# Moving the first query projection and a second output projection from the score banks into the PSUM ring, with one common cut for early fills

A Trainium2 kernel in raw Bass, reviewed for correctness before it was run.

## The reference

~~~python
import numpy as np
import jax
import jax.numpy as jnp
def _softmax(x, axis=-1):
    return jax.nn.softmax(x, axis=axis)
def _gelu(x):
    return jax.nn.gelu(x, approximate=True)
def _silu(x):
    return jax.nn.silu(x)
def _sigmoid(x):
    return jax.nn.sigmoid(x)
def _layernorm(x, axis=-1, eps=1e-5):
    m = jnp.mean(x, axis=axis, keepdims=True)
    v = jnp.var(x, axis=axis, keepdims=True)
    return (x - m) / jnp.sqrt(v + eps)
def _scatter_add(tgt, idx, src, axis=0):
    return tgt.at[idx].add(src)
def _segment_sum(src, seg, n):
    return jax.ops.segment_sum(src, seg, n)
kernel_name = 'mk_conv_seq_d1_conv_nchw512_e7c5f2'
def setup_inputs(seed: int = 0):
    np.random.seed(seed)
    _w = jnp.asarray
    def _rec_inputs():
        import jax
        import jax.numpy as jnp
        _gk = jax.random.key(seed)
        x = 7.22e-05 + 1 * jax.random.normal(jax.random.fold_in(_gk, 1), (16, 512, 32, 32), jnp.float32)
        return x
    x = _rec_inputs()
    def _L0_conv_setup():
        import jax, jax.numpy as jnp
        import numpy as np
        B, C, H, W = (16, 512, 32, 32)
        NUM_HEADS = 4
        HEAD_SIZE = C // NUM_HEADS
        EPS = 1e-05
        def _attention_block(x, gn_weight, gn_bias, qkv_w, qkv_b, out_w, out_b):
            b, c, h, w = x.shape
            mean = jnp.mean(x, axis=(1, 2, 3), keepdims=True)
            var = jnp.var(x, axis=(1, 2, 3), keepdims=True)
            y = (x - mean) / jnp.sqrt(var + EPS)
            y = y * gn_weight[None, :, None, None] + gn_bias[None, :, None, None]
            s = h * w
            y = y.reshape(b, c, s).transpose(0, 2, 1)
            qkv = y @ qkv_w.T + qkv_b
            q, k, v = jnp.split(qkv, 3, axis=-1)
            def heads(t):
                return t.reshape(b, s, NUM_HEADS, HEAD_SIZE).transpose(0, 2, 1, 3)
            q, k, v = (heads(q), heads(k), heads(v))
            scale = 1.0 / jnp.sqrt(jnp.float32(HEAD_SIZE))
            attn = jnp.einsum('bhqd,bhkd->bhqk', q, k) * scale
            attn = jax.nn.softmax(attn, axis=-1)
            o = jnp.einsum('bhqk,bhkd->bhqd', attn, v)
            o = o.transpose(0, 2, 1, 3).reshape(b, s, c)
            o = o @ out_w.T + out_b
            o = o.transpose(0, 2, 1).reshape(b, c, h, w)
            return x + o
        key = jax.random.key(seed)
        k1, k2, k3 = jax.random.split(key, 3)
        x = jax.random.normal(k1, (B, C, H, W), dtype=jnp.float32)
        qkv_w = jax.random.normal(k2, (3 * C, C), dtype=jnp.float32) * (1.0 / np.sqrt(C))
        qkv_b = jnp.zeros((3 * C,), dtype=jnp.float32)
        out_w = jax.random.normal(k3, (C, C), dtype=jnp.float32) * (1.0 / np.sqrt(C))
        out_b = jnp.zeros((C,), dtype=jnp.float32)
        gn_weight = jnp.ones((C,), dtype=jnp.float32)
        gn_bias = jnp.zeros((C,), dtype=jnp.float32)
        return {'x': x, 'gn_weight': gn_weight, 'gn_bias': gn_bias, 'qkv_w': qkv_w, 'qkv_b': qkv_b, 'out_w': out_w, 'out_b': out_b}
    _L0_conv_all = _L0_conv_setup()
    _L0_conv_in = {k: v for k, v in _L0_conv_all.items() if k in ('gn_weight', 'gn_bias', 'qkv_w', 'qkv_b', 'out_w', 'out_b', )}
    del _L0_conv_all
    return {
        "x": x,
        "L0_conv_gn_weight": _L0_conv_in["gn_weight"],
        "L0_conv_gn_bias": _L0_conv_in["gn_bias"],
        "L0_conv_qkv_w": _L0_conv_in["qkv_w"],
        "L0_conv_qkv_b": _L0_conv_in["qkv_b"],
        "L0_conv_out_w": _L0_conv_in["out_w"],
        "L0_conv_out_b": _L0_conv_in["out_b"],
    }
def reference(x, L0_conv_gn_weight, L0_conv_gn_bias, L0_conv_qkv_w, L0_conv_qkv_b, L0_conv_out_w, L0_conv_out_b):
    import jax
    import jax.numpy as jnp
    def _L0_conv_ref(x, gn_weight, gn_bias, qkv_w, qkv_b, out_w, out_b):
        import jax, jax.numpy as jnp
        import numpy as np
        B, C, H, W = (16, 512, 32, 32)
        NUM_HEADS = 4
        HEAD_SIZE = C // NUM_HEADS
        EPS = 1e-05
        def _attention_block(x, gn_weight, gn_bias, qkv_w, qkv_b, out_w, out_b):
            b, c, h, w = x.shape
            mean = jnp.mean(x, axis=(1, 2, 3), keepdims=True)
            var = jnp.var(x, axis=(1, 2, 3), keepdims=True)
            y = (x - mean) / jnp.sqrt(var + EPS)
            y = y * gn_weight[None, :, None, None] + gn_bias[None, :, None, None]
            s = h * w
            y = y.reshape(b, c, s).transpose(0, 2, 1)
            qkv = y @ qkv_w.T + qkv_b
            q, k, v = jnp.split(qkv, 3, axis=-1)
            def heads(t):
                return t.reshape(b, s, NUM_HEADS, HEAD_SIZE).transpose(0, 2, 1, 3)
            q, k, v = (heads(q), heads(k), heads(v))
            scale = 1.0 / jnp.sqrt(jnp.float32(HEAD_SIZE))
            attn = jnp.einsum('bhqd,bhkd->bhqk', q, k) * scale
            attn = jax.nn.softmax(attn, axis=-1)
            o = jnp.einsum('bhqk,bhkd->bhqd', attn, v)
            o = o.transpose(0, 2, 1, 3).reshape(b, s, c)
            o = o @ out_w.T + out_b
            o = o.transpose(0, 2, 1).reshape(b, c, h, w)
            return x + o
        return _attention_block(x, gn_weight, gn_bias, qkv_w, qkv_b, out_w, out_b)
    def _gn(v, G=32, eps=1e-5):
        B_, C_, H_, W_ = v.shape
        g = v.reshape(B_, G, C_ // G, H_, W_)
        m = jnp.mean(g, axis=(2, 3, 4), keepdims=True)
        s = jnp.var(g, axis=(2, 3, 4), keepdims=True)
        return ((g - m) / jnp.sqrt(s + eps)).reshape(v.shape)
    def _ln_c(v, eps=1e-6):
        m = jnp.mean(v, axis=1, keepdims=True)
        s = jnp.var(v, axis=1, keepdims=True)
        return (v - m) / jnp.sqrt(s + eps)
    def _ln_t(v, eps=1e-5):
        m = jnp.mean(v, axis=-1, keepdims=True)
        s = jnp.var(v, axis=-1, keepdims=True)
        return (v - m) / jnp.sqrt(s + eps)
    def _to_tokens(v):
        B_, C_, H_, W_ = v.shape
        return v.reshape(B_, C_, H_ * W_).transpose(0, 2, 1)
    def _from_tokens(t, like):
        B_, C_, H_, W_ = like.shape
        return t.transpose(0, 2, 1).reshape(B_, C_, H_, W_)
    x = _L0_conv_ref(x, L0_conv_gn_weight, L0_conv_gn_bias, L0_conv_qkv_w, L0_conv_qkv_b, L0_conv_out_w, L0_conv_out_b)
    return x
_drawn_inputs = setup_inputs
def setup_inputs(seed=0):
    import zlib
    import numpy as np
    out = dict(_drawn_inputs(seed))
    spreads = {'L0_conv_gn_weight': (1.0, 0.2),
     'L0_conv_gn_bias': (0.0, 0.1),
     'L0_conv_qkv_b': (0.0, 0.1),
     'L0_conv_out_b': (0.0, 0.1)}
    factors = {}
    for name, (base, spread) in spreads.items():
        noise = np.random.default_rng([zlib.crc32(name.encode()), seed]).standard_normal(out[name].shape)
        drawn = base * np.exp(spread * noise) if base else spread * noise
        out[name] = jnp.asarray(drawn.astype(out[name].dtype))
    for name, factor in factors.items():
        out[name] = (out[name] * factor).astype(out[name].dtype)
    return out
~~~

## The kernel before

This version passed the check below.

~~~python
from contextlib import ExitStack
import concourse.bass as bass
from concourse import mybir
F32 = mybir.dt.float32
F32R = mybir.dt.float32r
ALU = mybir.AluOpType
ACT = mybir.ActivationFunctionType
AX_X = mybir.AxisListType.X
P = 128
BATCHES, C, S = 16, 512, 1024
HEADS = 4
D = C // HEADS
CC = C // P
KEYS = S // P
HALF = 512
TILES = HALF // P
LAST = TILES - 1
FIRST = 2 * P
UNITS = 2 * HEADS
EPS = 1e-5
Q, K, V = 0, 1, 2
RING = 3
HI_SLOTS = 4
BN = 6
GAMMA, BETA, QKV_B, OUT_B = 0, CC, 2 * CC, 2 * CC + 3 * HEADS
VECTORS = OUT_B + CC
def fills(u, last):
    h, half = divmod(u, 2)
    if half == 0:
        after = [("mean", 0, 0)] if u == 4 and not last else []
        return [("vt", h, 1), ("turn_v", h, 0)], ("q", h, 1), [("turn_v", h, 1)], after
    if h < HEADS - 1:
        after = [("variance", 0, 0)] if u == 5 and not last else []
        return [("vt", h + 1, 0), ("q", h + 1, 0)], ("k", h + 1, 0), [], after
    project = [("project", 0, m) for m in range(CC)]
    if last:
        return project[:-1], project[-1], [], []
    return project + [("vt", 0, 0), ("q", 0, 0)], ("k", 0, 0), [], []
def in_ring(step):
    kind, h, n = step
    return kind in ("vt", "turned") or (kind, n) in (("turn_v", 0), ("project", 0)) or (
        kind == "q" and n == 0 and h > 0)
def split_in_two(step):
    return step[0] in ("q", "k", "turn_v", "turned")
def score_banks(step):
    kind, _, n = step
    if kind == "k":
        return 0, 1
    if kind == "q":
        return (0,) if n == 1 else (3,)
    return {"turn_v": (1,), "mean": (2,), "variance": (3,), "project": (n - 1,)}[kind]
class Tally:
    def __init__(self):
        self.ring = self.ring_hi = self.bank = self.bank_hi = 0
    def add(self, step):
        if in_ring(step):
            self.ring += 1
            self.ring_hi += split_in_two(step)
        else:
            self.bank += 1
            self.bank_hi += split_in_two(step)
def results(u, last):
    before, slipped, beside, after = fills(u, last)
    turned = [("turned", 0, c) for c in range(KEYS)]
    early = turned[:RING] + beside + turned[RING:KEYS // 2]
    return before + early + [slipped] + turned[KEYS // 2:-2] + after + turned[-2:]
PASSES = 3
def cut(unit):
    return CC * PASSES // 2 + (unit < UNITS - 1)
NO_LAST_HEAD = (HEADS - 1) * PASSES
def slip(step):
    return PASSES if step[0] == "k" else 2 * PASSES
TAIL = [("project", 1, m) for m in range(CC)]
HEAD_START = [("mean", 0, 0), ("variance", 0, 0), ("k", 0, 0), ("q", 0, 0), ("vt", 0, 0)]
START, BATCH = Tally(), Tally()
for _step in HEAD_START:
    START.add(_step)
for _u in range(UNITS):
    for _step in results(_u, False):
        BATCH.add(_step)
for _step in TAIL:
    BATCH.add(_step)
assert BATCH.ring % RING == 0
def attention_program(nc, x, w_qkv, w_out, vectors, out):
    ctx = ExitStack()
    with ctx:
        def sb(name, shape, dt=F32):
            return ctx.enter_context(nc.sbuf_tensor(name, shape, dt))
        def ps(name, shape):
            return ctx.enter_context(nc.psum_tensor(name, shape, F32))
        def sem(name):
            return ctx.enter_context(nc.semaphore(name))
        w_hi = sb("w_hi", [P, HEADS, 3, CC, D], F32R)
        w_lo = sb("w_lo", [P, HEADS, 3, CC, D], F32R)
        wo_hi = sb("wo_hi", [P, HEADS, C], F32R)
        wo_lo = sb("wo_lo", [P, HEADS, C], F32R)
        x_in = sb("x_in", [P, CC, S])
        y_hi = sb("y_hi", [P, CC, S], F32R)
        y_lo = sb("y_lo", [P, CC, S], F32R)
        q_hi = sb("q_hi", [P, HALF], F32R)
        q_lo = sb("q_lo", [P, HALF], F32R)
        k_hi = sb("k_hi", [P, S], F32R)
        k_lo = sb("k_lo", [P, S], F32R)
        vt = sb("vt", [P, S])
        v_hi = sb("v_hi", [P, KEYS, D], F32R)
        v_lo = sb("v_lo", [P, KEYS, D], F32R)
        probs = sb("probs", [P, TILES, S])
        turned_hi = sb("turned_hi", [P, HI_SLOTS, HALF], F32R)
        turned_lo = sb("turned_lo", [P, RING, HALF], F32R)
        o_hi = sb("o_hi", [P, HEADS, S], F32R)
        o_lo = sb("o_lo", [P, HEADS, S], F32R)
        rows = sb("rows", [P, CC, HALF])
        vec = sb("vec", [P, VECTORS])
        ident = sb("ident", [P, P])
        average = sb("average", [P, P])
        minus_half = sb("minus_half", [P, 1])
        bn = sb("bn", [P, 2 * CC, BN])
        part = sb("part", [P, 2])
        neg_mean = sb("neg_mean", [P, 1])
        offset = sb("offset", [P, 1])
        spread = sb("spread", [P, 1])
        variance = sb("variance", [P, 1])
        rstd = sb("rstd", [P, 1])
        gain = sb("gain", [P, CC])
        neg_max = sb("neg_max", [P, TILES])
        row_sum = sb("row_sum", [P, TILES])
        row_scale = sb("row_scale", [P, TILES])
        bank = ps("bank", [P, 4, HALF])
        ring = ps("ring", [P, RING, HALF])
        attended = ps("attended", [P, HALF])
        stage = probs[:, :, :].rearrange("p (s t) n -> p s (t n)", s=2)
        PIECE = 3 * CC * D
        staged = [stage[:, h % 2, 0:PIECE] for h in range(HEADS)]
        staged.append(rows[:, :, :].rearrange("p m n -> p (m n)"))
        vec_loaded = sem("vec_loaded")
        stage_loaded = [sem(f"stage_loaded{i}") for i in range(HEADS + 1)]
        x_loaded = [sem(f"x_loaded{i}") for i in range(CC)]
        rows_loaded = [sem(f"rows_loaded{i}") for i in range(CC)]
        rows_stored = [sem(f"rows_stored{i}") for i in range(CC)]
        constants_set = sem("constants_set")
        ident_cleared = sem("ident_cleared")
        q_bias_scaled = sem("q_bias_scaled")
        weight_scaled = sem("weight_scaled")
        weight_hi = sem("weight_hi")
        weight_split_dve = sem("weight_split_dve")
        weight_split_pool = sem("weight_split_pool")
        bn_done = sem("bn_done")
        part_ready = sem("part_ready")
        offset_ready = sem("offset_ready")
        spread_ready = sem("spread_ready")
        rstd_ready = sem("rstd_ready")
        gain_ready = sem("gain_ready")
        normalised = sem("normalised")
        y_hi_ready = sem("y_hi_ready")
        y_ready = sem("y_ready")
        scores_ready = sem("scores_ready")
        max_ready = sem("max_ready")
        exp_ready = sem("exp_ready")
        scale_ready = sem("scale_ready")
        probs_ready = sem("probs_ready")
        last_probs_ready = sem("last_probs_ready")
        ring_ready = sem("ring_ready")
        ring_hi = sem("ring_hi")
        ring_free = sem("ring_free")
        bank_ready = sem("bank_ready")
        bank_hi = sem("bank_hi")
        bank_free = sem("bank_free")
        attend_done = sem("attend_done")
        o_hi_ready = sem("o_hi_ready")
        attended_free = sem("attended_free")
        rows_ready = sem("rows_ready")
        dve_turn = sem("dve_turn")
        pool_turn = sem("pool_turn")
        pieces = [(w_hi[:, h, :, :, :].rearrange("p a c d -> p (a c d)"),
                   w_lo[:, h, :, :, :].rearrange("p a c d -> p (a c d)")) for h in range(HEADS)]
        pieces.append((wo_hi[:, :, :].rearrange("p h n -> p (h n)"),
                       wo_lo[:, :, :].rearrange("p h n -> p (h n)")))
        QUERY = CC * D
        SCALE = float(D) ** -0.5
        DVE_PIECES, POOL_PIECES = (0, 1, 2), (3, HEADS)
        def hi_written(i):
            return 2 * HEADS + 1 if i == HEADS else 2 * (i + 1)
        def bias(step):
            kind, h, n = step
            at = {"q": QKV_B + Q * HEADS + h, "k": QKV_B + K * HEADS + h,
                  "vt": QKV_B + V * HEADS + h, "project": OUT_B + n}[kind]
            return vec[:, at:at + 1]
        def psum_of(step, n):
            if in_ring(step):
                return ring[:, n.ring % RING, :]
            banks = score_banks(step)
            if len(banks) == 2:
                return bank[:, 0:2, :].rearrange("p b n -> p (b n)")
            return bank[:, banks[0], :]
        def pair_of(step):
            kind, h, n = step
            if kind == "q":
                return q_hi[:, :], q_lo[:, :]
            if kind == "k":
                return k_hi[:, :], k_lo[:, :]
            if kind == "turn_v":
                a = n * KEYS // 2
                return tuple(v[:, a:a + KEYS // 2, :].rearrange("p c d -> p (c d)") for v in (v_hi, v_lo))
            return turned_hi[:, n % HI_SLOTS, :], turned_lo[:, n % RING, :]
        def x_of(b, m, half):
            return x[b, m * P:(m + 1) * P, half * HALF:(half + 1) * HALF]
        block = ctx.enter_context(nc.Block())
        @block.sync
        def _(sp):
            for c in range(CC):
                sp.dma_start(x_in[:, c, :], x[0, c * P:(c + 1) * P, :]).then_inc(x_loaded[c], 16)
            for i in range(HEADS):
                if i >= 2:
                    sp.wait_ge(weight_split_dve, i - 1)
                sp.dma_start(staged[i], w_qkv[:, i, :]).then_inc(stage_loaded[i], 16)
            sp.dma_start(staged[HEADS], w_out).then_inc(stage_loaded[HEADS], 16)
            sp.wait_ge(weight_split_pool, len(POOL_PIECES))
            for m in range(CC):
                sp.dma_start(rows[:, m, :], x_of(0, m, 0)).then_inc(rows_loaded[m], 16)
            def batch(b, last):
                if not last:
                    sp.wait_ge(y_ready, CC * (b + 1))
                    for c in range(CC):
                        sp.dma_start(x_in[:, c, :], x[b + 1, c * P:(c + 1) * P, :]).then_inc(x_loaded[c], 16)
                for half in range(2):
                    for m in range(CC):
                        sp.wait_ge(rows_ready, 2 * CC * b + CC * half + m + 1)
                        sp.dma_start(out[b, m * P:(m + 1) * P, half * HALF:(half + 1) * HALF],
                                     rows[:, m, :]).then_inc(rows_stored[m], 16)
                    if half == 1 and last:
                        continue
                    for m in range(CC):
                        sp.wait_ge(rows_stored[m], 32 * b + 16 * half + 16)
                        sp.dma_start(rows[:, m, :], x_of(b + half, m, 1 - half)).then_inc(rows_loaded[m], 16)
            with sp.Fori(0, BATCHES - 1) as b:
                batch(b, False)
            batch(BATCHES - 1, True)
            for m in range(CC):
                sp.wait_ge(rows_stored[m], 32 * BATCHES)
        @block.gpsimd
        def _(pool):
            pool.memset(ident[:, :], 0.0).then_inc(ident_cleared, 1)
            pool.memset(average[:, :], 1.0 / P).then_inc(constants_set, 1)
            pool.memset(minus_half[:, :], -0.5).then_inc(constants_set, 1)
            pool.wait_ge(ident_cleared, 1)
            pool.affine_select(out=ident[:, :], in_=ident[:, :], compare_op=ALU.not_equal, fill=1.0, base=0,
                               pattern=[[-1, P]], channel_multiplier=1).then_inc(constants_set, 1)
            def hold(semaphore, value):
                pool.wait_ge(semaphore, value)
                pool.sem_inc(pool_turn, 1)
            def normalise(b, variance_at):
                pool.wait_ge(bank_free, variance_at)
                pool.tensor_tensor(rstd[:, :], variance[:, :], minus_half[:, :], ALU.pow).then_inc(rstd_ready, 1)
                pool.wait_ge(rstd_ready, b + 1)
                pool.tensor_tensor(gain[:, :], vec[:, GAMMA:GAMMA + CC], rstd[:, 0:1].broadcast_to([P, CC]),
                                   ALU.mult).then_inc(gain_ready, 1)
                hold(gain_ready, b + 1)
                for c in range(CC):
                    pool.tensor_scalar(x_in[:, c, :], x_in[:, c, :], neg_mean[:, 0:1], gain[:, c:c + 1],
                                       ALU.add, ALU.mult).then_inc(normalised, 1)
            def scale_rows(unit):
                for t in range(LAST):
                    hold(scale_ready, TILES * unit + t + 1)
                    pool.tensor_scalar(probs[:, t, :], probs[:, t, :], row_scale[:, t:t + 1], 1.0,
                                       ALU.mult, ALU.mult).then_inc(probs_ready, 1)
            pool.wait_ge(constants_set, 3)
            pool.wait_ge(vec_loaded, 16)
            normalise(0, 2)
            for i in POOL_PIECES:
                pool.wait_ge(weight_hi, hi_written(i))
                pool.tensor_tensor(pieces[i][1], staged[i], pieces[i][0].bitcast(F32),
                                   ALU.subtract).then_inc(weight_split_pool, 1)
            scale_rows(0)
            def batch(b, last):
                n = Tally()
                for u in range(UNITS):
                    for step in results(u, last):
                        n.add(step)
                        if step[0] == "variance":
                            variance_at = START.bank + BATCH.bank * b + n.bank
                    if u == 5 and not last:
                        normalise(b + 1, variance_at)
                    if u < UNITS - 1 or not last:
                        scale_rows(UNITS * b + u + 1)
            with pool.Fori(0, BATCHES - 1) as b:
                batch(b, False)
            batch(BATCHES - 1, True)
        @block.scalar
        def _(act):
            act.dma_start(vec[:, :], vectors).then_inc(vec_loaded, 16)
            def weights(i):
                act.wait_ge(stage_loaded[i], 16)
                hi = pieces[i][0]
                if i == HEADS:
                    act.activation(hi, staged[i], ACT.Copy).then_inc(weight_hi, 1)
                    return
                act.activation(staged[i][:, 0:QUERY], staged[i][:, 0:QUERY], ACT.Copy,
                               scale=SCALE).then_inc(weight_scaled, 1)
                act.activation(hi[:, QUERY:PIECE], staged[i][:, QUERY:PIECE], ACT.Copy).then_inc(weight_hi, 1)
                act.wait_ge(weight_scaled, i + 1)
                act.activation(hi[:, 0:QUERY], staged[i][:, 0:QUERY], ACT.Copy).then_inc(weight_hi, 1)
            def y_parts(b):
                for c in range(CC):
                    act.wait_ge(normalised, CC * b + c + 1)
                    act.activation(y_hi[:, c, :], x_in[:, c, :], ACT.Identity,
                                   bias=vec[:, BETA + c:BETA + c + 1]).then_inc(y_hi_ready, 1)
            def hi_part(step, b, n):
                if in_ring(step):
                    act.wait_ge(ring_ready, START.ring + BATCH.ring * b + n.ring + 1)
                    done = ring_hi
                else:
                    act.wait_ge(bank_ready, START.bank + BATCH.bank * b + n.bank + 1)
                    done = bank_hi
                if step[0] in ("q", "k"):
                    act.activation(pair_of(step)[0], psum(step, n), ACT.Identity, bias=bias(step)).then_inc(done, 1)
                else:
                    act.activation(pair_of(step)[0], psum(step, n), ACT.Copy).then_inc(done, 1)
            def psum(step, n):
                n.ring += START.ring
                where = psum_of(step, n)
                n.ring -= START.ring
                return where
            def exponentials(unit, turned=None):
                for t in range(TILES):
                    if turned is not None and t == 0:
                        act.wait_ge(ring_ready, turned)
                    act.wait_ge(max_ready, TILES * unit + t + 1)
                    s = 2 * (t % 2)
                    act.activation(probs[:, t, :], bank[:, s:s + 2, :].rearrange("p b n -> p (b n)"), ACT.Exp,
                                   bias=neg_max[:, t:t + 1], accum_out=row_sum[:, t:t + 1]).then_inc(exp_ready, 1)
            weights(0)
            weights(1)
            y_parts(0)
            for i in range(2, HEADS + 1):
                weights(i)
            act.wait_ge(q_bias_scaled, 1)
            before = Tally()
            for step in HEAD_START:
                if split_in_two(step):
                    act.wait_ge(bank_ready, before.bank + 1)
                    act.activation(pair_of(step)[0], psum_of(step, before), ACT.Identity,
                                   bias=bias(step)).then_inc(bank_hi, 1)
                before.add(step)
            act.wait_ge(weight_split_dve, len(DVE_PIECES))
            act.wait_ge(weight_split_pool, 1)
            exponentials(0)
            def batch(b, last):
                n = Tally()
                for u in range(UNITS):
                    h, half = divmod(u, 2)
                    if u == UNITS - 1 and not last:
                        y_parts(b + 1)
                    for step in results(u, last):
                        if step[0] == "turned" and step[2] >= HI_SLOTS:
                            act.wait_ge(attend_done, KEYS * (UNITS * b + u) + step[2] - HI_SLOTS + 1)
                        if split_in_two(step):
                            hi_part(step, b, n)
                        n.add(step)
                    act.wait_ge(attend_done, KEYS * (UNITS * b + u + 1))
                    act.activation(o_hi[:, h, half * HALF:(half + 1) * HALF], attended[:, :],
                                   ACT.Copy).then_inc(o_hi_ready, 1)
                    if u < UNITS - 1 or not last:
                        exponentials(UNITS * b + u + 1, START.ring + BATCH.ring * b + n.ring)
            with act.Fori(0, BATCHES - 1) as b:
                batch(b, False)
            batch(BATCHES - 1, True)
        @block.vector
        def _(dve):
            def weights(i):
                dve.wait_ge(weight_hi, hi_written(i))
                dve.tensor_tensor(pieces[i][1], staged[i], pieces[i][0].bitcast(F32),
                                  ALU.subtract).then_inc(weight_split_dve, 1)
            def partition_statistics(b):
                for c in range(CC):
                    dve.wait_ge(x_loaded[c], 16 * b + 16)
                    for half in range(2):
                        dve.bn_stats(bn[:, 2 * c + half, :],
                                     x_in[:, c, half * HALF:(half + 1) * HALF]).then_inc(bn_done, 1)
                dve.wait_ge(bn_done, 2 * CC * (b + 1))
                dve.sem_inc(dve_turn, 1)
                dve.bn_aggr(part[:, :], bn[:, :, :].rearrange("p a s -> p (a s)")).then_inc(part_ready, 1)
            def whole_mean(b, psum, ready_at):
                dve.wait_ge(bank_ready, ready_at)
                dve.tensor_scalar(neg_mean[:, :], psum[:, 0:1], -1.0, None, ALU.mult).then_inc(bank_free, 1)
                dve.wait_ge(bank_free, ready_at)
                dve.tensor_tensor(offset[:, :], part[:, 0:1], neg_mean[:, :], ALU.add).then_inc(offset_ready, 1)
                dve.wait_ge(offset_ready, b + 1)
                dve.scalar_tensor_tensor(spread[:, :], offset[:, :], offset[:, 0:1], part[:, 1:2], ALU.mult,
                                         ALU.add).then_inc(spread_ready, 1)
            def whole_variance(psum, ready_at):
                dve.wait_ge(bank_ready, ready_at)
                dve.tensor_scalar(variance[:, :], psum[:, 0:1], EPS, None, ALU.add).then_inc(bank_free, 1)
            def y_parts(b):
                for c in range(CC):
                    dve.wait_ge(y_hi_ready, CC * b + c + 1)
                    dve.scalar_tensor_tensor(y_lo[:, c, :], x_in[:, c, :], vec[:, BETA + c:BETA + c + 1],
                                             y_hi[:, c, :].bitcast(F32), ALU.add, ALU.subtract).then_inc(y_ready, 1)
            def softmax(unit, first_result=lambda: None, while_filling=lambda: None):
                def maximum(t):
                    dve.wait_ge(scores_ready, TILES * unit + t + 1)
                    s = 2 * (t % 2)
                    dve.tensor_reduce(neg_max[:, t:t + 1], bank[:, s:s + 2, :].rearrange("p b n -> p (b n)"),
                                      AX_X, ALU.max, negate=True).then_inc(max_ready, 1)
                def inverse(t):
                    dve.wait_ge(exp_ready, TILES * unit + t + 1)
                    dve.reciprocal(row_scale[:, t:t + 1], row_sum[:, t:t + 1]).then_inc(scale_ready, 1)
                for t in range(TILES):
                    maximum(t)
                    if t == 1:
                        inverse(0)
                        while_filling()
                        inverse(1)
                inverse(2)
                first_result()
                inverse(LAST)
                dve.wait_ge(scale_ready, TILES * (unit + 1))
                for a, z in ((0, FIRST), (FIRST, S)):
                    dve.tensor_scalar(probs[:, LAST, a:z], probs[:, LAST, a:z], row_scale[:, LAST:TILES], None,
                                      ALU.mult).then_inc(last_probs_ready, 1)
            def finish(step, b, n, start=START):
                kind, h, m = step
                ring_at = start.ring + BATCH.ring * b + n.ring + 1
                bank_at = start.bank + BATCH.bank * b + n.bank + 1
                at_start = Tally()
                at_start.ring = start.ring + n.ring
                psum = psum_of(step, at_start)
                free = ring_free if in_ring(step) else bank_free
                if kind == "mean":
                    whole_mean(b + (start is START), psum, bank_at)
                elif kind == "variance":
                    whole_variance(psum, bank_at)
                elif split_in_two(step):
                    hi, lo = pair_of(step)
                    if in_ring(step):
                        dve.wait_ge(ring_hi, BATCH.ring_hi * b + n.ring_hi + 1)
                    else:
                        dve.wait_ge(bank_hi, start.bank_hi + BATCH.bank_hi * b + n.bank_hi + 1)
                    if kind in ("q", "k"):
                        dve.scalar_tensor_tensor(lo, psum, bias(step), hi.bitcast(F32), ALU.add,
                                                 ALU.subtract).then_inc(free, 1)
                    else:
                        dve.tensor_tensor(lo, psum, hi.bitcast(F32), ALU.subtract).then_inc(free, 1)
                elif kind == "vt":
                    dve.wait_ge(ring_ready, ring_at)
                    dve.tensor_scalar(vt[:, m * HALF:(m + 1) * HALF], psum, bias(step), None,
                                      ALU.add).then_inc(free, 1)
                else:
                    if in_ring(step):
                        dve.wait_ge(ring_ready, ring_at)
                    else:
                        dve.wait_ge(bank_ready, bank_at)
                    dve.wait_ge(rows_loaded[m], 32 * b + 16 * h + 16)
                    dve.scalar_tensor_tensor(rows[:, m, :], psum, bias(step), rows[:, m, :], ALU.add,
                                             ALU.add).then_inc(rows_ready, 1)
                    dve.wait_ge(rows_ready, 2 * CC * b + CC * h + m + 1)
                    dve.sem_inc(free, 1)
            dve.wait_ge(vec_loaded, 16)
            dve.tensor_scalar(vec[:, QKV_B:QKV_B + HEADS], vec[:, QKV_B:QKV_B + HEADS], SCALE, None,
                              ALU.mult).then_inc(q_bias_scaled, 1)
            dve.memset(offset[:, :], 0.0).then_inc(attended_free, 1)
            partition_statistics(0)
            before = Tally()
            def take_first(step):
                finish(step, 0, before, Tally())
                before.add(step)
            for step in HEAD_START[:2]:
                take_first(step)
            weights(0)
            weights(1)
            y_parts(0)
            weights(2)
            for step in HEAD_START[2:-1]:
                take_first(step)
            softmax(0, while_filling=lambda: take_first(HEAD_START[-1]))
            def batch(b, last):
                n = Tally()
                def take(step):
                    finish(step, b, n)
                    n.add(step)
                for u in range(UNITS):
                    h, half = divmod(u, 2)
                    if u == 3 and not last:
                        partition_statistics(b + 1)
                    if u == UNITS - 1 and not last:
                        y_parts(b + 1)
                    for step in results(u, last)[1 if u > 0 else 0:]:
                        if step[0] == "turned" and step[2] >= RING:
                            dve.wait_ge(attend_done, KEYS * (UNITS * b + u) + step[2] - RING + 1)
                        take(step)
                    dve.wait_ge(o_hi_ready, UNITS * b + u + 1)
                    at = slice(half * HALF, (half + 1) * HALF)
                    dve.tensor_tensor(o_lo[:, h, at], attended[:, :], o_hi[:, h, at].bitcast(F32),
                                      ALU.subtract).then_inc(attended_free, 1)
                    first = results(u + 1, last)[0] if u < UNITS - 1 else TAIL[0]
                    if u < UNITS - 1 or not last:
                        softmax(UNITS * b + u + 1, lambda: take(first))
                for step in TAIL[0 if last else 1:]:
                    take(step)
            with dve.Fori(0, BATCHES - 1) as b:
                batch(b, False)
            batch(BATCHES - 1, True)
        @block.tensor
        def _(pe):
            def product(psum, a, z, stationary, moving, contractions, begin=0, end=None):
                last = PASSES * contractions - 1
                for m in range(begin, last + 1 if end is None else end):
                    i, which = divmod(m, PASSES)
                    s_hi, s_lo = stationary(i)
                    m_hi, m_lo = moving(i)
                    left, right = ((s_hi, m_hi), (s_hi, m_lo), (s_lo, m_hi))[which]
                    done = nc.tensor.matmul(psum[:, a:z], left, right, start=(m == 0), stop=(m == last))
                return done
            def project_y(psum, h, which, half, begin=0, end=None):
                at = slice(half * HALF, (half + 1) * HALF)
                return product(psum, 0, HALF, lambda c: (w_hi[:, h, which, c, :], w_lo[:, h, which, c, :]),
                               lambda c: (y_hi[:, c, at], y_lo[:, c, at]), CC, begin, end)
            def run(step, psum, begin=0, end=CC * PASSES):
                kind, h, n = step
                if kind == "q":
                    return project_y(psum, h, Q, n, begin, end)
                if kind == "vt":
                    return project_y(psum, h, V, n, begin, end)
                if kind == "k":
                    project_y(bank[:, 0, :], h, K, 0, begin, end)
                    return project_y(bank[:, 1, :], h, K, 1, begin, end)
                if kind == "turn_v":
                    for i in range(KEYS // 2):
                        c = n * (KEYS // 2) + i
                        done = nc.tensor.transpose(psum[:, i * P:(i + 1) * P], vt[:, c * P:(c + 1) * P], ident[:, :])
                    return done
                if kind == "mean":
                    return nc.tensor.matmul(psum[:, 0:1], average[:, :], part[:, 0:1], start=True, stop=True)
                if kind == "variance":
                    return nc.tensor.matmul(psum[:, 0:1], average[:, :], spread[:, :], start=True, stop=True)
                at = slice(h * HALF, (h + 1) * HALF)
                return product(psum, 0, HALF,
                               lambda c: (wo_hi[:, c, n * P:(n + 1) * P], wo_lo[:, c, n * P:(n + 1) * P]),
                               lambda c: (o_hi[:, c, at], o_lo[:, c, at]), CC, begin, end)
            def score_tile(t):
                s = 2 * (t % 2)
                tile = slice(t * P, (t + 1) * P)
                for half in range(2):
                    at = slice(half * HALF, (half + 1) * HALF)
                    done = product(bank[:, s + half, :], 0, HALF, lambda i: (q_hi[:, tile], q_lo[:, tile]),
                                   lambda i: (k_hi[:, at], k_lo[:, at]), 1)
                return done
            def scores(free_at, unit, begin_fill=lambda: None):
                pe.wait_ge(bank_free, free_at)
                for t in range(TILES):
                    if t == 2:
                        begin_fill()
                    if t >= 2:
                        pe.wait_ge(exp_ready, TILES * unit + t - 1)
                    score_tile(t).then_inc(scores_ready, 1)
            pe.wait_ge(constants_set, 3)
            before = Tally()
            for step in HEAD_START[:-1]:
                begin = 0
                if step[0] == "mean":
                    pe.wait_ge(part_ready, 1)
                elif step[0] == "variance":
                    pe.wait_ge(spread_ready, 1)
                elif step[0] == "k":
                    pe.wait_ge(weight_split_dve, 1)
                    for c in range(CC - 1):
                        pe.wait_ge(y_ready, c + 1)
                        run(step, psum_of(step, before), PASSES * c, PASSES * (c + 1))
                    pe.wait_ge(y_ready, CC)
                    begin = PASSES * (CC - 1)
                elif step[0] == "q":
                    pe.wait_ge(bank_free, 2)
                run(step, psum_of(step, before), begin).then_inc(bank_ready, 1)
                before.add(step)
            step = HEAD_START[-1]
            cut_at = (CC - 1) * PASSES
            run(step, psum_of(step, before), 0, cut_at)
            scores(START.bank, 0, lambda: run(step, psum_of(step, before), cut_at).then_inc(ring_ready, 1))
            pe.wait_ge(weight_split_dve, len(DVE_PIECES))
            pe.wait_ge(weight_split_pool, len(POOL_PIECES) - 1)
            def batch(b, last):
                n = Tally()
                def ring_bank():
                    pe.wait_ge(ring_free, BATCH.ring * b + START.ring + max(n.ring + 1 - RING, 0))
                    return ring[:, (START.ring + n.ring) % RING, :]
                def fill(step, unit, begin=0, end=CC * PASSES):
                    kind, h, m = step
                    if begin == 0:
                        if in_ring(step):
                            ring_bank()
                        elif min(score_banks(step)) < 2:
                            pe.wait_ge(exp_ready, TILES * unit + TILES - 1)
                        else:
                            pe.wait_ge(exp_ready, TILES * unit + TILES)
                        if kind == "q" and m == 1 and h == 0:
                            pe.wait_ge(bank_free, START.bank + BATCH.bank * b + n.bank)
                        if kind == "k" and h == 0:
                            pe.wait_ge(bank_free, START.bank + BATCH.bank * b + n.bank - 1)
                        if kind == "turn_v" and m == 1:
                            pe.wait_ge(ring_free, START.ring + BATCH.ring * b + n.ring - 1)
                        if kind == "vt" and h == 0 and m == 0:
                            pe.wait_ge(y_ready, CC * (b + 2))
                        if kind == "mean":
                            pe.wait_ge(part_ready, b + 2)
                        if kind == "variance":
                            pe.wait_ge(spread_ready, b + 2)
                        if kind == "project" and m == 0 and not isinstance(b, int):
                            pe.wait_ge(weight_split_pool, len(POOL_PIECES))
                    if kind == "project" and m == 0 and begin == (NO_LAST_HEAD if last and h == 1 else 0):
                        pe.wait_ge(attended_free, UNITS * b + (UNITS if h == 0 else UNITS + 1))
                    at_start = Tally()
                    at_start.ring = START.ring + n.ring
                    done = run(step, psum_of(step, at_start), begin, end)
                    if end == CC * PASSES:
                        done.then_inc(ring_ready if in_ring(step) else bank_ready, 1)
                        n.add(step)
                def turn(c):
                    where = ring_bank()
                    if c == FIRST // P:
                        pe.wait_ge(last_probs_ready, 2 * unit + 2)
                    for t in range(TILES):
                        done = nc.tensor.transpose(where[:, t * P:(t + 1) * P], probs[:, t, c * P:(c + 1) * P],
                                                   ident[:, :])
                    done.then_inc(ring_ready, 1)
                    n.add(("turned", 0, c))
                def turn_first(unit):
                    wheres, counts = [], []
                    for c in range(2):
                        wheres.append(ring_bank())
                        n.add(("turned", 0, c))
                        counts.append(START.ring + BATCH.ring * b + n.ring)
                    pe.wait_ge(probs_ready, LAST * (unit + 1))
                    for t in range(TILES):
                        if t == LAST:
                            pe.wait_ge(last_probs_ready, 2 * unit + 1)
                        for c in range(2):
                            done = nc.tensor.transpose(wheres[c][:, t * P:(t + 1) * P],
                                                       probs[:, t, c * P:(c + 1) * P], ident[:, :])
                            if t == LAST:
                                done.then_inc(ring_ready, 1)
                    return counts
                def attend(c, turned_at):
                    pe.wait_ge(ring_free, turned_at)
                    product(attended, 0, HALF, lambda i: (v_hi[:, i, :], v_lo[:, i, :]),
                            lambda i: (turned_hi[:, i % HI_SLOTS, :], turned_lo[:, i % RING, :]), KEYS, PASSES * c,
                            PASSES * (c + 1)).then_inc(attend_done, 1)
                for u in range(UNITS):
                    unit = UNITS * b + u
                    before, slipped, beside, after = fills(u, last)
                    for i, step in enumerate(before):
                        fill(step, unit, cut(u) if i == 0 and u > 0 else 0)
                    fill(slipped, unit, 0, CC * PASSES - slip(slipped))
                    for step in beside:
                        fill(step, unit)
                        v_at = START.bank + BATCH.bank * b + n.bank
                    turned_at = turn_first(unit)
                    def turn_next():
                        turn(len(turned_at))
                        turned_at.append(START.ring + BATCH.ring * b + n.ring)
                    fill(slipped, unit, CC * PASSES - slip(slipped))
                    for step in after:
                        fill(step, unit)
                    turn_next()
                    pe.wait_ge(attended_free, unit + 1)
                    for c in range(KEYS):
                        if len(turned_at) < KEYS:
                            turn_next()
                        if c == KEYS // 2 and u % 2 == 0:
                            pe.wait_ge(bank_free, v_at)
                        attend(c, turned_at[c])
                    if u < UNITS - 1:
                        first = fills(u + 1, last)[0][0]
                    else:
                        first = TAIL[0]
                    if u < UNITS - 1 or not last:
                        scores(START.bank + BATCH.bank * b + n.bank, unit + 1,
                               lambda: fill(first, unit + 1, 0, cut(u + 1)))
                if last:
                    fill(TAIL[0], UNITS * b + UNITS - 1, 0, NO_LAST_HEAD)
                for i, step in enumerate(TAIL):
                    fill(step, UNITS * b + (UNITS - 1 if last else UNITS),
                         0 if i > 0 else NO_LAST_HEAD if last else cut(UNITS))
            with pe.Fori(0, BATCHES - 1) as b:
                batch(b, False)
            batch(BATCHES - 1, True)
def kernel(x, L0_conv_gn_weight, L0_conv_gn_bias, L0_conv_qkv_w, L0_conv_qkv_b, L0_conv_out_w, L0_conv_out_b):
    import numpy as np
    from concourse import bacc
    from concourse.bass_utils import run_bass_kernel_spmd
    def columns(v):
        return np.asarray(v).reshape(-1, P).T
    x = np.asarray(x)
    arrays = {
        "x_dram": np.ascontiguousarray(x.reshape(BATCHES, C, S)),
        "w_qkv_dram": np.ascontiguousarray(
            np.asarray(L0_conv_qkv_w).reshape(3, HEADS, D, CC, P).transpose(4, 1, 0, 3, 2).reshape(P, HEADS, 3 * CC * D)),
        "w_out_dram": np.ascontiguousarray(
            np.asarray(L0_conv_out_w).reshape(C, HEADS, D).transpose(2, 1, 0).reshape(P, HEADS * C)),
        "vectors_dram": np.ascontiguousarray(np.concatenate(
            [columns(L0_conv_gn_weight), columns(L0_conv_gn_bias), columns(L0_conv_qkv_b), columns(L0_conv_out_b)], axis=1)),
    }
    nc = bacc.Bacc("TRN2", target_bir_lowering=False, num_devices=1)
    args = [nc.dram_tensor(name, a.shape, F32, kind="ExternalInput").ap() for name, a in arrays.items()]
    out = nc.dram_tensor("out_dram", (BATCHES, C, S), F32, kind="ExternalOutput").ap()
    attention_program(nc, *args, out)
    r = run_bass_kernel_spmd(nc, [arrays], core_ids=[0])
    return r.results[0]["out_dram"].reshape(x.shape)
~~~

## The change

The change takes `q(0,0)` and `project(·,1)` out of the four score banks and puts them in the three-bank ring, so that every `q` with `n == 0` is handled alike and the output projections occupy only banks 0 and 1. Banks 2 and 3 are left to the scores and the two statistics. With the steps uniform, the fill begun between score tiles can be cut at one constant, `CUT`. The start-up code, the tallies and the `ring_hi` base are adjusted for a `q` that now arrives through the ring.

~~~diff
--- before.py
+++ after.py
@@ -37,19 +37,16 @@
         return project[:-1], project[-1], [], []
     return project + [("vt", 0, 0), ("q", 0, 0)], ("k", 0, 0), [], []
 def in_ring(step):
     kind, h, n = step
-    return kind in ("vt", "turned") or (kind, n) in (("turn_v", 0), ("project", 0)) or (
-        kind == "q" and n == 0 and h > 0)
+    return kind in ("vt", "turned") or (kind, n) in (("turn_v", 0), ("q", 0), ("project", 0), ("project", 1))
 def split_in_two(step):
     return step[0] in ("q", "k", "turn_v", "turned")
 def score_banks(step):
     kind, _, n = step
     if kind == "k":
         return 0, 1
-    if kind == "q":
-        return (0,) if n == 1 else (3,)
-    return {"turn_v": (1,), "mean": (2,), "variance": (3,), "project": (n - 1,)}[kind]
+    return {"q": (0,), "turn_v": (1,), "mean": (2,), "variance": (3,), "project": (n - 2,)}[kind]
 class Tally:
     def __init__(self):
         self.ring = self.ring_hi = self.bank = self.bank_hi = 0
     def add(self, step):
@@ -64,10 +61,9 @@
     turned = [("turned", 0, c) for c in range(KEYS)]
     early = turned[:RING] + beside + turned[RING:KEYS // 2]
     return before + early + [slipped] + turned[KEYS // 2:-2] + after + turned[-2:]
 PASSES = 3
-def cut(unit):
-    return CC * PASSES // 2 + (unit < UNITS - 1)
+CUT = CC * PASSES // 2 + 1
 NO_LAST_HEAD = (HEADS - 1) * PASSES
 def slip(step):
     return PASSES if step[0] == "k" else 2 * PASSES
 TAIL = [("project", 1, m) for m in range(CC)]
@@ -336,11 +332,14 @@
             act.wait_ge(q_bias_scaled, 1)
             before = Tally()
             for step in HEAD_START:
                 if split_in_two(step):
-                    act.wait_ge(bank_ready, before.bank + 1)
+                    if in_ring(step):
+                        act.wait_ge(ring_ready, before.ring + 1)
+                    else:
+                        act.wait_ge(bank_ready, before.bank + 1)
                     act.activation(pair_of(step)[0], psum_of(step, before), ACT.Identity,
-                                   bias=bias(step)).then_inc(bank_hi, 1)
+                                   bias=bias(step)).then_inc(ring_hi if in_ring(step) else bank_hi, 1)
                 before.add(step)
             act.wait_ge(weight_split_dve, len(DVE_PIECES))
             act.wait_ge(weight_split_pool, 1)
             exponentials(0)
@@ -431,9 +430,9 @@
                     whole_variance(psum, bank_at)
                 elif split_in_two(step):
                     hi, lo = pair_of(step)
                     if in_ring(step):
-                        dve.wait_ge(ring_hi, BATCH.ring_hi * b + n.ring_hi + 1)
+                        dve.wait_ge(ring_hi, start.ring_hi + BATCH.ring_hi * b + n.ring_hi + 1)
                     else:
                         dve.wait_ge(bank_hi, start.bank_hi + BATCH.bank_hi * b + n.bank_hi + 1)
                     if kind in ("q", "k"):
                         dve.scalar_tensor_tensor(lo, psum, bias(step), hi.bitcast(F32), ALU.add,
@@ -566,15 +565,14 @@
                         pe.wait_ge(y_ready, c + 1)
                         run(step, psum_of(step, before), PASSES * c, PASSES * (c + 1))
                     pe.wait_ge(y_ready, CC)
                     begin = PASSES * (CC - 1)
-                elif step[0] == "q":
-                    pe.wait_ge(bank_free, 2)
-                run(step, psum_of(step, before), begin).then_inc(bank_ready, 1)
+                run(step, psum_of(step, before), begin).then_inc(ring_ready if in_ring(step) else bank_ready, 1)
                 before.add(step)
             step = HEAD_START[-1]
             cut_at = (CC - 1) * PASSES
             run(step, psum_of(step, before), 0, cut_at)
+            pe.wait_ge(ring_free, before.ring)
             scores(START.bank, 0, lambda: run(step, psum_of(step, before), cut_at).then_inc(ring_ready, 1))
             pe.wait_ge(weight_split_dve, len(DVE_PIECES))
             pe.wait_ge(weight_split_pool, len(POOL_PIECES) - 1)
             def batch(b, last):
@@ -646,9 +644,9 @@
                 for u in range(UNITS):
                     unit = UNITS * b + u
                     before, slipped, beside, after = fills(u, last)
                     for i, step in enumerate(before):
-                        fill(step, unit, cut(u) if i == 0 and u > 0 else 0)
+                        fill(step, unit, CUT if i == 0 and u > 0 else 0)
                     fill(slipped, unit, 0, CC * PASSES - slip(slipped))
                     for step in beside:
                         fill(step, unit)
                         v_at = START.bank + BATCH.bank * b + n.bank
@@ -672,14 +670,14 @@
                     else:
                         first = TAIL[0]
                     if u < UNITS - 1 or not last:
                         scores(START.bank + BATCH.bank * b + n.bank, unit + 1,
-                               lambda: fill(first, unit + 1, 0, cut(u + 1)))
+                               lambda: fill(first, unit + 1, 0, CUT))
                 if last:
                     fill(TAIL[0], UNITS * b + UNITS - 1, 0, NO_LAST_HEAD)
                 for i, step in enumerate(TAIL):
                     fill(step, UNITS * b + (UNITS - 1 if last else UNITS),
-                         0 if i > 0 else NO_LAST_HEAD if last else cut(UNITS))
+                         0 if i > 0 else NO_LAST_HEAD if last else CUT)
             with pe.Fori(0, BATCHES - 1) as b:
                 batch(b, False)
             batch(BATCHES - 1, True)
 def kernel(x, L0_conv_gn_weight, L0_conv_gn_bias, L0_conv_qkv_w, L0_conv_qkv_b, L0_conv_out_w, L0_conv_out_b):
~~~

## The check

The check is the build for the chip, then a run in the instruction-level simulator with its race detector on. The run must end, and the outputs must be finite and agree with the reference within bounds. The ways it can end:

A. it passes
B. a data race: two accesses to the same memory (SBUF, PSUM or DRAM) that nothing orders, a PSUM bank conflict among them
C. a semaphore race: a wait that different increments can meet, or an increment or clear that is not ordered with a wait and can change what the wait sees
D. deadlock or hang: instructions wait on each other for ever, whether the build finds the cycle, the simulator stops, or the run times out
E. NaN or inf turns up in an output or on the way
F. wrong values: finite, but they differ from the reference by more than the check allows
G. a read of memory that was never written or still holds another tile's data, or an access out of bounds
H. the build refuses the kernel: no space, an operand or instruction that the hardware rules do not allow, or a check of the builder such as low-precision accumulation
I. the chip stops the program with an error

## The review, before the run

**Counts.**
- START is now ring 2, ring_hi 1, bank 3, bank_hi 1.
- Ring results per batch are seven units of 10, then 12 for unit 7, then 2 for TAIL. That gives 84, a multiple of 3, so the assert holds and slots repeat from trip to trip.
- Bank results per batch are 2, 1, 2, 1, 3, 2, 2, 3 and 2 for TAIL, which is 18.

**Start-up: safe.**
- `q` goes to ring slot 0 and `vt` to slot 1.
- ACT waits `ring_ready` 1 and increments `ring_hi`. DVE waits `start.ring_hi + … + 1`, which is 1 here and has base 1 in the batches.
- `pe.wait_ge(ring_free, before.ring)` waits for 1, so `q_lo` is written before unit 0's scores.
- `bank_free` 3 covers mean, variance and `k`. The dropped `bank_free` 2 wait protected bank 3, which `q` no longer uses.

**Ring reuse: safe.** `ring_bank` waits for the result three places back. For the first results of a batch it waits for everything earlier, which also orders `vt(0,0)` before its transposes.

**`q(0,0)` before the next scores: safe.** `bank_free` no longer covers it. Every `attend` waits on `ring_free` for a turned block that follows `q` in the ring, and all eight run before `scores`.

**`CUT` = 7: safe.** The early part and the resumption use the same constant. The projection's `attended_free` wait still precedes its first pass.

**TAIL: safe.** In a looped batch, banks 0 and 1 wait for `exp_ready` of tile 2. The next batch's `q(0,1)` waits for all earlier `bank_free`. In the last batch, the waits in `attend` cover `project(0,2)` and `project(0,3)`.

**Deadlock.** DVE takes results in the order in which PE produces them within ring and bank. Inside the batches, the row loads wait on earlier stores. No cycle found.

**Least trusted: unit 7 of a looped batch, where `k(0,0)` takes banks 0 and 1.** The guard in `fill` is unchanged:

`if kind == "k" and h == 0: pe.wait_ge(bank_free, START.bank + BATCH.bank * b + n.bank - 1)`

Before the change, the bank results ahead of `k` were `project` 1, 2, 3 in banks 0, 1, 2 and then `q(0,0)` in bank 3. The `- 1` excused only `q(0,0)`, whose bank `k` does not touch. At b = 0 the wait was 4 + 17 − 1 = 20, so all the projections had been read.

Now the bank results ahead of `k` are `project(0,2)` in bank 0 and `project(0,3)` in bank 1. Units 0 to 6 leave `n.bank` at 13, and these two make it 15. The wait is 3 + 15 − 1 = 17. That is the release of `project(0,2)`; `project(0,3)` is number 18. The last bank result is now one that `k` overwrites.

The first portion of `k` runs `project_y(bank[:, 0, :], …)` and then `project_y(bank[:, 1, :], …)` for passes 0 to 8. PE therefore writes bank 1 while DVE may still be reading it in `dve.scalar_tensor_tensor(rows[:, m, :], psum, …)` for m = 3.

No other wait closes this:
- The `vt(0,0)` fill waits `ring_free` 72 (unit 6's results) and `y_ready`, which DVE signals before it takes `project(0,3)`.
- The `q(0,0)` fill waits `ring_free` 73, which is `project(0,0)`.
- `k` also waits `exp_ready` for this unit, which precedes all of it.
- The `turn_first` waits come only after `k` has written bank 1.

In time, nine matmuls into bank 0 probably let DVE finish first, so the values would likely be right. That is timing, not order. The Trainium skill's PSUM page says two engines on one bank and quadrant must be kept apart by a semaphore, and a race detector should report this pair in the first batch.

Chances: A 6%, B 87%, C 2%, D 2%, E 0%, F 2%, G 0%, H 1%, I 0%.

Forecast: B

## The result

The version failed with a data race.

~~~text
PsumBankConflict: PSUM bank conflict (core 0): PE WRITE(bank) and the earlier DVE READ(bank) both use PSUM bank 1, partitions 0-31, and nothing orders them: the earlier instruction is DVE instruction #214 and engine PE is only synchronized with DVE instructions through #213. Two engines may not access one 2048-byte PSUM bank within the same 32-partition quadrant at the same time, reads included and whether or not their bytes overlap (here partitions 0-127 on DVE and 0-127 on PE): the bank is one single-ported RAM per partition and the hardware does not arbitrate. On trn2 the NEFF runs to completion and NRT reports TRAINIUM_NC_ERROR_TYPE_PSUM_COLLISION (NRT_EXEC_COMPLETED_WITH_ERR, code 1004), a colliding read can return corrupted data and a colliding Activation or DVE write is mostly dropped; measured for every pairing of a PE write, an Activation read or write and a DVE read or write in one block, clean across quadrants and across banks. Order the two with a semaphore wait, or put them on different banks. (neuron-cc's scheduler fences such pairs, in a pass concourse does not run; Tile serializes the accesses to each PSUM bank.)
Prior Instruction I-2324 : DVE TensorScalarPtr wait:S[rows_loaded3]>=R[DVE_tmp_2273] out=[dt.float32@rows_set+1536:[[2048, 128], [1, 512]]] in=[dt.float32@bank_set+512:[[2048, 128], [1, 512]], dt.float32@vec_set+23:[[24, 128], [1, 1]], dt.float32@rows_set+1536:[[2048, 128], [1, 512]]] op0=AluOpType.add reverse0=False op1=AluOpType.add reverse1=False apply_transpose=False is_tensor_scalar_addr=False is_scalar_tensor_tensor=True is_tensor_tensor_scan=False negate_second_output=False  update:S[rows_ready]++1
Current Instruction I-4396 :  PE Matmult out=[dt.float32@bank_set+512:[[2048, 128], [1, 512]]] in=[dt.float32r@y_hi_set+512:[[4096, 128], [1, 512]], dt.float32r@w_hi_set+512:[[6144, 128], [1, 128]]] start_tensor_calc=True stop_tensor_calc=False tile_size=(128, 128) tile_position=(0, 0) 
~~~

## The repair

A later version passed the same check. Against the failing version:

~~~diff
--- before.py
+++ after.py
@@ -589,10 +589,8 @@
                             pe.wait_ge(exp_ready, TILES * unit + TILES - 1)
                         else:
                             pe.wait_ge(exp_ready, TILES * unit + TILES)
-                        if kind == "q" and m == 1 and h == 0:
+                        if h == 0 and (kind == "k" or (kind == "q" and m == 1)):
                             pe.wait_ge(bank_free, START.bank + BATCH.bank * b + n.bank)
-                        if kind == "k" and h == 0:
-                            pe.wait_ge(bank_free, START.bank + BATCH.bank * b + n.bank - 1)
                         if kind == "turn_v" and m == 1:
                             pe.wait_ge(ring_free, START.ring + BATCH.ring * b + n.ring - 1)
                         if kind == "vt" and h == 0 and m == 0:
~~~

## Why

**The lines at fault.** The wait that guards the next batch's first key projection was left as it stood:

`if kind == "k" and h == 0:`
`pe.wait_ge(bank_free, START.bank + BATCH.bank * b + n.bank - 1)`

`k` fills banks 0 and 1. The `- 1` lets `k` start while the most recent score-bank result may still be unread. That was sound while `q(0,0)`, the result just before `k`, sat in bank 3.

The change to `in_ring` moved `q(0,0)` and `project(0,1)` to the ring. `score_banks` now maps `project` to `(n - 2,)`. The last score-bank result before `k(0,0)` is therefore `project(0,3)`, in bank 1, which `k` overwrites.

**The arithmetic.**
- Before the loop, mean, variance and `k` give `START.bank` = 3.
- Units 0 to 6 add 2, 1, 2, 1, 3, 2 and 2, which is 13. `project(0,2)` and `project(0,3)` make `n.bank` 15.
- In the trip b = 0 the wait is 3 + 15 − 1 = 17, reached when `project(0,2)` is released. `project(0,3)` is release 18.

**How the message fits.** The DVE instruction reads `bank_set+512`, which is bank 1, and writes `rows_set+1536`, which is m = 3. Its bias is `vec_set+23`, and `OUT_B` is 20, so it is a `project` step with m = 3.

The PE instruction writes `bank_set+512` from `w_hi_set+512` and `y_hi_set+512`, with `start_tensor_calc=True`. Those operands are head 0's K weights and the second half of the positions in `y_hi`, both for the first channel chunk. It is the first matmul of `project_y(bank[:, 1, :], h, K, 1, begin, end)`.

The instruction numbers agree too, if DVE instructions are counted from the start, with `wait_ge` and `sem_inc` left out:
- 35 instructions run before the loop.
- In trip b = 0, unit 6 ends, with the softmax for unit 7 and `project(0,0)`, at 207.
- The four instructions of `y_parts` reach 211.
- `project(0,1)`, `project(0,2)` and `project(0,3)` are 212, 213 and 214.

This matches "only synchronized with DVE instructions through #213".

Nothing else orders the pair. The ring waits of `vt(0,0)` and `q(0,0)` reach back no later than `project(0,0)`. `y_ready` comes from the `y_parts` instructions, up to 211. The waits in `turn_first` stand after the first part of `k`.

**The repair.** The new condition puts `k` with h = 0 under the wait that `q(0,1)` already had:

`if h == 0 and (kind == "k" or (kind == "q" and m == 1)):`

It waits for the full count, `START.bank` plus `n.bank`, which is 3 + 15 = 18 in the first trip. DVE raises `bank_free` for `project(0,3)` only after `dve.wait_ge(rows_ready, 2 * CC * b + CC * h + m + 1)`, so the read has finished. Every use of banks 0 and 1 before `k` is then released.

This cures the fault: it adds a real order between the read and the write. No new cycle arises, because `project(0,3)` is issued before `k` and its reader waits on nothing that `k` produces. The repaired version passed.

The removed two-line rule is the faulty one. For `q(0,1)` the wait is unchanged. The start-up waits, the `ring_hi` base and `CUT` are untouched by the repair and have no part in the fault.

**Not settled.** No run shows whether the two accesses overlapped in time or whether values went wrong. What the longer wait costs is not shown either.

## On a chip

It can do harm: the Trainium skill's page "PSUM — Partial Sum Buffer" states that the hardware does not arbitrate when two engines use one bank and quadrant together, that the run ends with error 1004, and that colliding reads mostly return wrong data. Here such a read would put wrong values into the residual rows on their way to the output. A collision needs a real overlap in time, and no chip run is shown.

## The review in hindsight

The review named the fault, the bank, both instructions and the letter. What decided it was asking what the `- 1` had excused: "The `- 1` excused only `q(0,0)`, whose bank `k` does not touch." It then recounted the results ahead of `k` under the new layout and got 17 against the 18 that was needed. The tool's numbers 213 and 214 fall on the two projections it named.

It also closed the other routes one by one before settling: `ring_free` 72 and 73, `y_ready`, `exp_ready` and the position of `turn_first`. That is what made the forecast firm, since another wait before the write could have covered the gap.

One loose statement is that nine matmuls "probably let DVE finish first". It rests on no timing shown, and it passes over the DVE instruction's own wait on `rows_loaded[3]`. The forecast did not depend on it.

## What to carry to other kernels

When a result moves to another buffer, revisit every wait whose threshold counts results, even those the change does not touch. An offset such as `- 1` encodes which result comes last and where it lives. List the results ahead of the wait under the new layout, with their banks, and check that each one that shares a bank with the next write is included in the count. For PSUM, count by bank and engine: an engine that writes a bank needs a wait on another engine's earlier read of the same bank and quadrant, even if that read is likely to finish first.
